# A change to a kernel

A Trainium2 kernel in raw Bass. Each change is traced through the code before it is run; then its result is given, and at the end why.

## The inputs

From the reference program:

~~~python
kernel_name = 'mk_xattn_ffn_d2_seqx_r8_9327f2'
~~~

The reference program's inputs, by name, type and shape:

~~~text
x: float32 [128, 64, 128]
ctx_1024: float32 [128, 64, 128]
L0_xattn_Wq: float32 [128, 128]
L0_xattn_bq: float32 [128]
L0_xattn_Wo: float32 [128, 128]
L0_xattn_bo: float32 [128]
L0_ffn_centroids: float32 [64, 128]
L0_ffn_expert_biases: float32 [64]
L0_ffn_Ws_up: float32 [128, 64]
L0_ffn_Ws_down: float32 [64, 128]
L0_ffn_W_up: float32 [64, 128, 64]
L0_ffn_W_down: float32 [64, 64, 128]
L1_xattn_Wq: float32 [128, 128]
L1_xattn_bq: float32 [128]
L1_xattn_Wk: float32 [128, 128]
L1_xattn_bk: float32 [128]
L1_xattn_Wv: float32 [128, 128]
L1_xattn_bv: float32 [128]
L1_xattn_Wo: float32 [128, 128]
L1_xattn_bo: float32 [128]
L1_ffn_weight: float32 [128, 128]
L1_ffn_ln_gamma: float32 [128]
L1_ffn_ln_beta: float32 [128]
~~~

## The kernel

This version passes the check below. Parts that the changes do not touch are left out, as marked.

~~~python
from contextlib import ExitStack
import numpy as np
import concourse.bass as bass
from concourse import mybir
F32 = mybir.dt.float32
F32R = mybir.dt.float32r
BF16 = mybir.dt.bfloat16
F16 = mybir.dt.float16
I32 = mybir.dt.int32
ALU = mybir.AluOpType
ACT = mybir.ActivationFunctionType
AX = mybir.AxisListType
P = 128
S = 64
D = 128
TILES = 64
H = 16
HD = D // H
E = 64
# ... lines 20 to 27 left out
def at_least(eng, sem, value):
    if isinstance(value, int) and value <= 0:
        return
    eng.wait_ge(sem, value)
# ... lines 32 to 35 left out
def pipeline(eng, count, lag, unroll, step, looped=None):
# ... lines 37 to 39 left out
    looped = count if looped is None else looped
# ... lines 41 to 53 left out
def attention(nc, cst, dram, x, ctxT, x_res, raw, held, norms, routing, shared, sem, n_tiles=TILES):
    peeled = 16
    looped = n_tiles - 16
    pieces = looped // 4 - peeled // 4
    piece = PAIRS * P // pieces
    with ExitStack() as mem:
# ... lines 60 to 64 left out
        mv = sb("a_mv", [P, 2, 2])
        ve = sb("a_ve", [P, 2, 1])
        rstd = sb("a_rstd", [P, 2, 1])
        xn = sb("a_xn", [P, 2, D])
# ... lines 69 to 91 left out
        pj = psum("pj", [P, 4, P])
        pt_in = pj[:, 3, :]
        pj_aff = pj[:, 0:2, :].rearrange("p a (b e) -> p (a b) e", e=E)
        ps = shared[:, :, 0:4 * S].rearrange("p g (h k) -> p g h k", k=S)
# ... lines 96 to 106 left out
        normed = sem("a_normed")
        biased = sem("a_biased")
        turned = sem("a_turned")
# ... lines 110 to 112 left out
        v_out = sem("a_v_out")
# ... lines 114 to 146 left out
        raw_read = sem("a_raw_read")
# ... lines 148 to 162 left out
        with nc.Block() as block:
# ... lines 164 to 206 left out
            def _(dve):
# ... lines 208 to 211 left out
                def aggregate(t, r):
                    wait_apart(dve, stats, 2 * t + 1, idle["dve"])
                    nc.vector.bn_aggr(mv[:, r % 2, :], st[:, r % 2, :]).then_inc(stats, 1)
                def norm(t, r):
                    at_least(dve, rstd_done, 2 * t + 2)
                    at_least(dve, turned, t - 1)
                    nc.vector.tensor_scalar(xn[:, r % 2, :], x_res[:, bass.ds(t, 1), :], mv[:, r % 2, 0:1],
                                            rstd[:, r % 2, :], ALU.subtract, ALU.mult).then_inc(normed, 1)
                def row_max(t, r):
                    at_least(dve, scored, t + 1)
                    nc.vector.tensor_reduce(by_group(mx[:, r % 2, :]), ps, AX.X, ALU.max).then_inc(maxed, 1)
# ... lines 223 to 231 left out
                def scale_out(t, r):
                    at_least(dve, recip, t + 1)
                    at_least(dve, o_turned, t - 1)
                    nc.vector.tensor_tensor(o[:, r % 2], po[:, :, 0:8], rden[:, r % 2, :].unsqueeze(2).to_broadcast([P, H, HD]),
                                            ALU.mult).then_inc(scaled, 1)
# ... lines 237 to 241 left out
                def route(t, r):
                    if not isinstance(t, int):
                        return
                    if t in late:
                        late[t]()
                    if t == 10:
                        at_least(dve, added, 4)
                        norms.take_stats(x_res, 0)
                    if t == 11:
                        norms.aggregate(dve, 0, idle["dve"])
                    if t == looped + 5:
                        routing.top_of(dve, 0)
                    if t == looped + 6:
                        routing.mark(dve, 0, (0, 1))
                    if t == looped + 7:
                        routing.mark(dve, 0, (2, 3))
                    if t == looped + 8:
                        routing.compare(dve, 0)
                    if looped + 9 <= t < looped + 13:
                        routing.invert(dve, 0, t - (looped + 9))
                    if t == looped + 15:
                        routing.add_up(dve, 0)
                        routing.add_eps(dve, 0)
                        routing.normalise(dve, 0)
                order = ((invert_sum, 6), (scale_out, 6), (shift, 4), (norm, 1), (add_out, 6), (stats_of, 0),
                         (aggregate, 0), (route, 0), (row_max, 3))
                turn = in_order(order, n_tiles)
# ... lines 269 to 276 left out
                def weight_mean():
                    dve.wait_ge(w_summed, 1)
                    nc.vector.tensor_scalar(cst["beta"][:], p_beta, 1.0 / (D * D), None, ALU.mult).then_inc(w_chain, 1)
# ... lines 280 to 284 left out
                def weight_round():
                    dve.wait_ge(w_chain, 4)
                    nc.vector.tensor_scalar(cst["wt"][:], wt_raw, wabs[:], 1.5 * 2 ** 23, ALU.mult, ALU.add).then_inc(w_chain, 1)
# ... lines 288 to 294 left out
                def step(t, r):
# ... lines 296 to 309 left out
                    if isinstance(t, int) and t == n_tiles + 1:
                        at_least(dve, norms.normed, 1)
                        norms.take_stats(x_res, 1)
                    if isinstance(t, int) and t == n_tiles + 2:
                        norms.aggregate(dve, 1, idle["dve"])
                nc.vector.memset(cst["ones"][:], 1.0)
# ... lines 316 to 321 left out
                pipeline(dve, n_tiles, peeled, 4, step, looped)
            @block.gpsimd
            def _(pool):
# ... lines 325 to 330 left out
                def expand(t, k):
                    at_least(pool, qk_out, t + 1)
                    at_least(pool, scored, t - 1)
                    nc.gpsimd.tensor_tensor(kx[:, k], qkT[:, k, 1].unsqueeze(2).to_broadcast([P, 2, 4, S]),
                                            cst["hmask"][:].unsqueeze(1).unsqueeze(3).to_broadcast([P, 2, 4, S]),
                                            ALU.mult).then_inc(keys, 1)
                def low_part(t, k):
                    cols = bass.ds((t // 4 - peeled // 4) * piece + (k % 2) * (piece // 2), piece // 2)
                    wait_apart(pool, high, t + k + 1, idle["pool"])
                    nc.gpsimd.tensor_tensor(cst[("wul", "wdl")[k // 2]][:, cols], raw[:, k // 2, cols],
                                            cst[("wuh", "wdh")[k // 2]][:, cols].bitcast(F32), ALU.subtract).then_inc(raw_read, 1)
                def step(t, r):
# ... lines 343 to 348 left out
                    if live(t, 3, n_tiles):
# ... lines 350 to 360 left out
                    if isinstance(t, int) and t == looped + 4:
                        routing.ends(pool, nc.gpsimd, "pool", 0)
                    if isinstance(t, int) and t == looped + 5:
                        routing.fourth_powers(pool, nc.gpsimd, "pool", 0, (0,))
                    if isinstance(t, int) and t == looped + 6:
                        routing.fourth_powers(pool, nc.gpsimd, "pool", 0, (1,))
                    if isinstance(t, int) and t == looped + 7:
                        routing.denominator(pool, nc.gpsimd, "pool", 0)
                    if isinstance(t, int) and t == looped + 8:
                        routing.low_part(pool, 0, 0)
                    if isinstance(t, int) and t == looped + 13:
                        routing.weigh_all(pool, nc.gpsimd, "pool", 0)
                    if isinstance(t, int) and t == looped + 14:
                        routing.weigh_top(pool, nc.gpsimd, "pool", 0)
                    if live(t, 0, n_tiles):
                        at_least(pool, stats, 2 * t + 2)
                        wait_apart(pool, normed, t - 1, idle["pool"])
                        nc.gpsimd.tensor_scalar(ve[:, r % 2, :], mv[:, r % 2, 1:2], 1e-5, None, ALU.add).then_inc(rstd_done, 1)
                        at_least(pool, rstd_done, 2 * t + 1)
                        nc.gpsimd.tensor_tensor(rstd[:, r % 2, :], ve[:, r % 2, :], cst["mhalf"][:], ALU.pow).then_inc(rstd_done, 1)
                    if live(t, 5, n_tiles):
                        at_least(pool, normed, t - 4)
                        nc.gpsimd.tensor_tensor(x_res[:, bass.ds(t - 5, 1), :], x_res[:, bass.ds(t - 5, 1), :],
                                                cst["boe"][:].unsqueeze(1), ALU.add).then_inc(biased, 1)
                    if isinstance(t, int) and t == looped + 16:
                        routing.gates_of(pool, nc.gpsimd, "pool", 0)
                def part(level):
                    return cst["ident"][0:3, level:level + 1]
                def bias_high():
                    pool.wait_ge(tables_landed, 16 * len(tables))
                    pool.wait_ge(o_bias_out, 1)
                    nc.gpsimd.tensor_scalar(braw[:, 0:2, :], braw[:, 0:2, :], float(S), None, ALU.mult).then_inc(parts, 1)
                    pool.wait_ge(parts, 1)
# ... lines 394 to 399 stand in the diff
                def bias_middle():
                    pool.wait_ge(parts, 4)
                    nc.gpsimd.tensor_copy(bpart[:], braw).then_inc(parts, 1)
                    pool.wait_ge(parts, 5)
                    nc.gpsimd.tensor_tensor(braw, braw, bpart[:], ALU.subtract).then_inc(parts, 1)
                def bias_add():
                    pool.wait_ge(parts, 6)
                    nc.gpsimd.tensor_scalar(bpart[:], bpart[:], part(1), None, ALU.mult).then_inc(parts, 1)
# ... lines 408 to 410 left out
                def bias_low():
                    pool.wait_ge(parts, 8)
                    nc.gpsimd.tensor_scalar(bpart[:], braw, part(2), None, ALU.mult).then_inc(parts, 1)
# ... lines 414 to 416 left out
                bias_parts = {looped: bias_high, looped + 1: bias_rest, looped + 2: bias_first, looped + 3: bias_middle,
                              looped + 9: bias_add, looped + 10: bias_add_on, looped + 11: bias_low, looped + 12: bias_low_on}
                pipeline(pool, n_tiles, peeled, 4, step, looped)
# ... lines 420 to 422 left out
            def _(act):
# ... lines 424 to 431 left out
                def probs_out(t, r):
                    at_least(act, p_turned, 2 * t + 1)
                    at_least(act, weighed, t - 1)
                    nc.scalar.copy(pT[:, r % 2, 0:4], ppT[:, 0:4, :]).then_inc(p_out, 1)
                def probs_out_on(t, r):
                    at_least(act, p_turned, 2 * t + 2)
                    nc.scalar.copy(pT[:, r % 2, 4:8], ppT[:, 4:8, :]).then_inc(p_out, 1)
                def turned_copy(t, r):
                    at_least(act, turned, t + 1)
                    at_least(act, projected, t - 3)
                    nc.scalar.copy(xcT[:, r % 4, 0, :], pt_in).then_inc(turned_out, 1)
                    if isinstance(t, int) and t == looped:
                        act.wait_ge(raw_read, looped - peeled)
                    if isinstance(t, int) and looped <= t < looped + 2:
                        routing.pair_out(pj, t - looped)
                    if isinstance(t, int) and t == looped + 2:
                        routing.affinities_out(act, pj_aff, 0)
                def o_copy(t, r):
                    at_least(act, o_turned, t + 1)
                    at_least(act, wo_done, t - 1)
                    nc.scalar.copy(oT[:, r % 2], po_turned).then_inc(o_out, 1)
                def qk_copy(t, r):
                    at_least(act, projected, t + 1)
                    at_least(act, scored, t - 1)
                    nc.scalar.activation(qkT[:, r % 2].rearrange("p i b q -> p i (b q)"), pj[:, 0:2, :], ACT.Identity,
                                         bias=cst["bqc"][:]).then_inc(qk_out, 1)
                def v_copy(t, r):
# ... lines 459 to 461 left out
                    for b in range(2):
                        for d in range(2):
                            ins = nc.scalar.copy(vx[64 * d:64 * d + 64, r % 4, :, b, d, 0:8],
                                                 pj[64 * b:64 * b + 64, 2, :].rearrange("p (a c d) -> p a c d", c=2, d=8)[:, :, d, :])
                    ins.then_inc(v_out, 1)
                def exponent(t, r):
                    at_least(act, shifted, t + 1)
                    nc.scalar.activation(prob[:, r % 2], prob[:, r % 2], ACT.Exp).then_inc(exped, 1)
                act.sem_inc(high, peeled)
                def high_part(t, k):
                    if isinstance(t, int):
                        return
                    if k == 0:
                        at_least(act, raw_landed, 16 * 10)
                    cols = bass.ds(((t - k) // 4 - peeled // 4) * piece + (k % 2) * (piece // 2), piece // 2)
                    nc.scalar.copy(cst[("wuh", "wdh")[k // 2]][:, cols], raw[:, k // 2, cols]).then_inc(high, 1)
                order = ((high_part, 0), (turned_copy, 2), (probs_out, 5), (o_copy, 6), (probs_out_on, 5), (exponent, 4), (qk_copy, 2),
                         (v_copy, 2))
                turn = in_order(order, n_tiles)
                def step(t, r):
                    turn(t, r)
                    if isinstance(t, int) and t == n_tiles + 2:
                        routing.gates_copy(act, pj, 0)
                    if isinstance(t, int) and t == n_tiles + 4:
                        act.wait_ge(preset_dve, 1)
                        nc.scalar.activation(warm[:], cst["mhalf"][:], ACT.Silu)
# ... lines 488 to 493 stand in the diff
                    if isinstance(t, int) and t == 0:
                        pe.wait_ge(masked, 1)
                    if isinstance(t, int) and t == 2:
                        pe.wait_ge(w_chain, 1)
                        nc.tensor.matmul(p_beta, cst["ones"][:], wabs[:], start=True, stop=True).then_inc(w_summed, 1)
                    for half in range(2):
                        for b in range(2):
                            for g in range(4):
                                rows = slice(32 * g, 32 * g + 32)
                                nc.tensor.matmul(ps[64 * b:64 * b + 64, g, :, 32 * half:32 * half + 32],
                                                 cst["maskq"][rows, half, 64 * b:64 * b + 64], cst["maskk"][rows],
                                                 start=(half == 0), stop=False)
                    for g in range(4):
                        rows = slice(32 * g, 32 * g + 32)
                        for b in range(2):
# ... lines 509 to 518 stand in the diff
                def turn_probs_on(t, r):
                    at_least(pe, p_out, 2 * t)
                    for j in range(4, 8):
                        ins = nc.tensor.transpose(ppT[:, j, :], prob[:, r % 2, 2 * j:2 * j + 2].rearrange("p a k -> p (a k)"),
# ... lines 523 to 538 stand in the diff
                    at_least(pe, turned_out, t + 1)
                    at_least(pe, loaded[r % 4], (t // 4) * 32 + 32 if isinstance(t, int) else (t - r % 4) * 8 + 32)
                    if isinstance(t, int) and looped <= t < looped + 3:
                        pe.wait_ge((routing.half_out, routing.turned_out, routing.aff_out)[t - looped], 1)
                    nc.tensor.matmul(pj[:, 0:2, :], cst["Wq"][:], xcT[:, r % 4], start=True, stop=True)
                    nc.tensor.matmul(pj[:, 2, :], xcT[:, r % 4, 1, :], cst["Wq"][:], start=True, stop=True).then_inc(projected, 1)
                def weigh(t, r):
                    if isinstance(t, int) and t == n_tiles - 2:
                        pe.wait_ge(shifted, n_tiles)
                        pe.wait_ge(raw_read, looped - peeled)
                        pe.wait_ge(routing.x_low, 1)
                        up_ahead(nc, cst, routing, shared, range(0, 2))
                    if isinstance(t, int) and t == n_tiles - 1:
                        up_ahead(nc, cst, routing, shared, range(4, 6))
                    at_least(pe, p_out, 2 * t + 2)
                    at_least(pe, v_out, t + 1)
# ... lines 555 to 560 left out
                def out_project(t, r):
                    if isinstance(t, int) and t == n_tiles - 2:
                        up_ahead(nc, cst, routing, shared, range(2, 4))
                    if isinstance(t, int) and t == n_tiles - 1:
# ... lines 565 to 567 left out
                    if isinstance(t, int) and t == n_tiles - 1:
                        up_ahead(nc, cst, routing, shared, range(11, 12))
                order = ((weigh, 6), (turn_probs, 5), (turn_in, 2), (turn_probs_on, 5), (turn_o, 6), (project, 2),
                         (out_project, 6), (scores, 3))
                turn = in_order(order, n_tiles)
                def step(t, r):
                    if isinstance(t, int) and t == 0:
                        pe.wait_ge(preset_dve, 1)
# ... lines 576 to 581 stand in the diff
                        pe.wait_ge(w_out, 1)
                        nc.tensor.matmul(p_bias, bv1col[:].to_broadcast([P, 3]), cst["w1T"][:, 3, :], start=True, stop=False)
                        nc.tensor.matmul(p_bias, cst["ones"][0:1, 0:3], bo1row[:], start=False, stop=True).then_inc(o_bias_made, 1)
# ... lines 585 to 587 left out
                    if isinstance(t, int) and t == 2:
# ... lines 589 to 591 left out
                        nc.tensor.matmul(ppT[:, 0, :], cst["ones"][0:1, :], borow[:], start=False, stop=True)
                        nc.tensor.transpose(ppT[:, 1, 0:E], cent[:], cst["ident"][0:E, 0:E]).then_inc(bias_made, 1)
                    if isinstance(t, int) and t == 3:
                        pe.wait_ge(weights_landed, 16 * len(late_weights))
# ... lines 596 to 604 stand in the diff
        self.nc = nc
        sb = lambda name, shape: mem.enter_context(nc.sbuf_tensor(name, shape, F32))
        self.st = sb("r_st", [P, 4, 6])
        self.mv = sb("r_mv", [P, 4, 2])
# ... lines 609 to 611 left out
        self.xn = sb("r_xn", [P, 4, D])
# ... lines 613 to 615 left out
        self.normed = sem("r_normed")
# ... lines 617 to 620 left out
    def aggregate(self, dve, c, idle):
        wait_apart(dve, self.stats, 2 * c + 1, idle)
        for j in range(4):
            ins = self.nc.vector.bn_aggr(self.mv[:, j, :], self.st[:, j, :])
# ... lines 625 to 629 left out
    def roots(self, pool, half, c, idle):
        ops = self.nc.gpsimd
        wait_apart(pool, self.stats, 2 * c + 2, idle)
        ops.tensor_scalar(self.ve[:], self.mv[:, :, 1], 1e-5, None, ALU.add).then_inc(self.rstd_done, 1)
        wait_apart(pool, self.rstd_done, 2 * c + 1, idle)
        ops.tensor_tensor(self.rstd[:], self.ve[:], half[:].to_broadcast([P, 4]), ALU.pow).then_inc(self.rstd_done, 1)
    def centre(self, x_res, c):
        ops = self.nc.gpsimd
        ops.tensor_tensor(self.xc[:], x_res[:, bass.ds(c * 4, 4), :], self.mv[:, :, 0:1].to_broadcast([P, 4, D]),
                          ALU.subtract).then_inc(self.centred, 1)
    def scale(self, pool, c, idle):
# ... lines 641 to 643 left out
        ops.tensor_tensor(self.xn[:], self.xc[:], self.rstd[:].unsqueeze(2).to_broadcast([P, 4, D]), ALU.mult).then_inc(self.normed, 1)
class Routing:
    SPREAD = 4
    def __init__(self, nc, mem, sem, cst, raw, norms):
        self.nc, self.cst, self.norms = nc, cst, norms
# ... lines 649 to 680 left out
        self.turned = sem("r_turned")
# ... lines 682 to 690 left out
        self.powers = sem("r_powers")
        self.summed = sem("r_summed")
        self.inverted = sem("r_inverted")
        self.weighed = sem("r_weighed")
        self.added_up = sem("r_added_up")
        self.normaliser = sem("r_normaliser")
        self.gates = sem("r_gates")
        self.g_turned = sem("r_g_turned")
        self.g_out = sem("r_g_out")
        self.stored = sem("r_stored")
        self.spread = [sem(f"r_spread{k}") for k in range(self.SPREAD)]
        self.idle = {e: sem(f"r_idle_{e}") for e in ("dve", "act", "pool", "sp", "pe")}
    def turn_in(self, pe, pt, c):
        at_least(pe, self.norms.normed, c + 1)
        at_least(pe, self.g_out, c)
        for j in range(4):
            ins = self.nc.tensor.transpose(pt[:, j, :], self.norms.xn[:, j, :], self.cst["ident"][:])
        ins.then_inc(self.turned, 1)
    def turn_pair(self, pt, k):
        for j in range(2):
            ins = self.nc.tensor.transpose(pt[:, j, :], self.norms.xn[:, 2 * k + j, :], self.cst["ident"][:])
        if k == 1:
            ins.then_inc(self.turned, 1)
    def pair_out(self, pt, k):
        self.nc.scalar.copy(self.xs[:, 2 * k:2 * k + 2, :], pt[:, 0:2, :])
        ins = self.nc.scalar.copy(self.xh[:, 0, 256 * k:256 * k + 256], pt[:, 0:2, :].rearrange("p j t -> p (j t)"))
        ins.then_inc((self.half_out, self.turned_out)[k], 1)
    def await_turned(self, eng, c):
        wait_apart(eng, self.turned, c + 1, self.idle["pool"])
    def turned_copy(self, act, pt, c):
        at_least(act, self.turned, c + 1)
        self.nc.scalar.copy(self.xs, pt[:])
    def high_part(self, act, pt, b):
        self.nc.scalar.copy(self.xh[:, b, :], pt[:].rearrange("p j t -> p (j t)")).then_inc(self.turned_out, 1)
# ... lines 725 to 728 left out
    def affinities(self, pe, pt_aff, c):
        at_least(pe, self.turned_out, c + 1)
        for j in range(4):
            ins = self.nc.tensor.matmul(pt_aff[:, j, :], self.xs[:, j, :], self.cst["centT"][:], start=True, stop=True)
        ins.then_inc(self.affine, 1)
    def affinities_out(self, act, pt_aff, c):
        at_least(act, self.affine, c + 1)
        self.nc.scalar.copy(self.aff, pt_aff)
        self.nc.scalar.activation(self.th, pt_aff, ACT.Tanh, scale=0.125).then_inc(self.aff_out, 1)
    def ends(self, eng, ops, name, c):
# ... lines 739 to 742 left out
        ops.tensor_scalar(self.uv[:, 1], self.th, -1.0, 1.0, ALU.mult, ALU.add).then_inc(self.powers, 1)
    def fourth_powers(self, eng, ops, name, c, times=(0, 1)):
        for k in times:
            wait_apart(eng, self.powers, 3 * c + 1 + k, self.idle[name])
            ops.tensor_tensor(self.uv, self.uv, self.uv, ALU.mult).then_inc(self.powers, 1)
# ... lines 748 to 767 left out
        ins = self.nc.vector.reciprocal(self.gate[:, tile, :], self.den[:, tile, :])
# ... lines 769 to 773 left out
    def weigh_all(self, eng, ops, name, c):
        wait_apart(eng, self.inverted, c + 1, self.idle[name])
        ops.tensor_tensor(self.w_all, self.uv[:, 0], self.gate, ALU.mult).then_inc(self.weighed, 1)
    def weigh_top(self, eng, ops, name, c):
        wait_apart(eng, self.compared, c + 1, self.idle[name])
        wait_apart(eng, self.weighed, 2 * c + 1, self.idle[name])
        ops.tensor_tensor(self.w_top, self.w_all, self.chosen, ALU.mult).then_inc(self.weighed, 1)
# ... lines 781 to 786 left out
    def normalise(self, dve, c):
        wait_apart(dve, self.added_up, 2 * c + 2, self.idle["dve"])
        self.nc.vector.reciprocal(self.wrec, self.wsum_e).then_inc(self.normaliser, 1)
    def gates_of(self, eng, ops, name, c):
        wait_apart(eng, self.normaliser, c + 1, self.idle[name])
        ops.tensor_tensor(self.cw, self.w_top, self.wrec.unsqueeze(2).to_broadcast([P, 4, E]), ALU.mult).then_inc(self.gates, 1)
    def turn_gates(self, pe, pt, c):
        wait_apart(pe, self.gates, c + 1, self.idle["pe"])
        wait_apart(pe, self.aff_out, c + 1, self.idle["pe"])
        for j in range(4):
            ins = self.nc.tensor.transpose(pt[0:E, j, :], self.cw[:, j, :], self.cst["ident"][:])
        ins.then_inc(self.g_turned, 1)
    def gates_copy(self, act, pt, c):
        at_least(act, self.g_turned, c + 1)
        at_least(act, self.stored, 16 * c)
        self.nc.scalar.copy(self.cwF, pt[0:E]).then_inc(self.g_out, 1)
# ... lines 803 to 818 left out
def experts(nc, cst, x_res, norms, routing, entry, y_mean, y_rstd, shared, sem, chunks=TILES // 4):
# ... lines 820 to 824 left out
    with ExitStack() as mem:
# ... lines 826 to 837 left out
        py = psum("e_py", [P, 512])
        pt = psum("e_pt", [P, 4, P])
        pt_aff = pt[:, 0:2, :].rearrange("p a (b e) -> p (a b) e", e=E)
# ... lines 841 to 872 left out
        with nc.Block() as block:
            @block.gpsimd
            def _(pool):
# ... lines 876 to 878 left out
                def y_root(c):
                    after(y_stats, 2 * c + 2)
                    nc.gpsimd.tensor_scalar(y_ve[:], y_mv[:, :, 1:2], 1e-5, None, ALU.add).then_inc(y_eps, 1)
                    nc.gpsimd.tensor_tensor(y_mean[:, bass.ds(c * 4, 4)], y_mv[:, :, 0], cst["ones"][:, 0:4],
                                            ALU.mult).then_inc(y_rooted, 1)
# ... lines 884 to 943 left out
            def _(dve):
# ... lines 945 to 963 left out
                def step(n, r, chunk):
                    i = r % GROUPS
                    if live(n, 0, turns) and i < FULL:
# ... lines 967 to 971 left out
                        nc.vector.tensor_tensor(flat(m[r % 3][:]), flat(pu[r % 3]), flat(gt[i % SPREAD]), ALU.mult).then_inc(gated, 1)
# ... lines 973 to 1057 left out
            def _(pe):
# ... lines 1059 to 1061 left out
                        ins = nc.tensor.transpose(pt[:, j, :], yT[:, j * P:(j + 1) * P], cst["ident"][:])
# ... lines 1063 to 1082 left out
                def step(n, r, chunk):
# ... lines 1084 to 1104 left out
                    if i == 13 and exists(c + 1):
                        wait_apart(pe, y_added, c, idle["pe"])
                        routing.turn_gates(pe, pt, c + 1)
# ... lines 1108 to 1111 left out
def dft_tables():
    f = np.concatenate([np.arange(S // 2 + 1), np.arange(1, S // 2)])
    second = np.arange(S) > S // 2
    angle = 2 * np.pi * np.outer(f, np.arange(S)) / S
    cos, sin = np.cos(angle), np.sin(angle)
    weight = np.where((f == 0) | (f == S // 2), 1.0, 2.0)[:, None] / S
    sign = np.where(second, -1.0, 1.0)[:, None]
    alone = ((f == 0) | (f == S // 2))[:, None]
    rows = lambda m: np.kron(np.eye(2), m).reshape(2, S, P).transpose(1, 0, 2).reshape(P, P)
# ... lines 1121 to 1126 left out
class Entry:
    def __init__(self, nc, held, ctx, sem):
        self.nc, self.ctx = nc, ctx
        self.cin = held[:, 0:1024].rearrange("p (r j d) -> p r j d", r=4, j=2)
        self.xn = held[:, 1024:1536].rearrange("p (r j d) -> p r j d", r=2, j=2)
        self.yT = held[:, 1536:2048]
        self.loaded = [sem(f"n_loaded{r}") for r in range(4)]
        self.normed = sem("n_normed")
    def load(self, sp, n):
        sp.dma_start(self.cin[:, n % 4], self.ctx[2 * n:2 * n + 2].rearrange("a p d -> p a d")).then_inc(self.loaded[n % 4], 16)
    def norm_in(self, x_res, y_mean, y_rstd, n):
        for j in range(2):
            t = 2 * n + j
            ins = self.nc.vector.tensor_scalar(self.xn[:, n % 2, j], x_res[:, t, :], y_mean[:, t:t + 1], y_rstd[:, t:t + 1],
                                               ALU.subtract, ALU.mult)
        ins.then_inc(self.normed, 1)
    def transforms(self, shared, n):
        return shared[:, n % 2].rearrange("p (j i d) -> p j i d", j=2, i=2)
    def transform(self, pe, cst, pf, n):
        pe.wait_ge(self.normed, n + 1)
        pe.wait_ge(self.loaded[n % 4], 16 * (n // 4 + 1))
        for j in range(2):
            for i, src in enumerate((self.xn[:, n % 2, j], self.cin[:, n % 4, j])):
                ins = self.nc.tensor.matmul(pf[:, j, i, :], src, cst["dft"][:, 0:P], start=True, stop=True)
        return ins
def tail(nc, cst, entry, x_res, y_mean, y_rstd, xnT, amax, shared, sem):
    N = TILES // 2
    STEPS = N + 14
    SLOTS = 8
    APART = 8
    DRAINED = N - 10
    G = 8
    EXT = S + TOP - DELAYS
    LAST = slice(TILES - 4, TILES)
    LAST_GROUP = N // 4 - 1
    CHAIN_STEP = N + 3
    BY_DVE = (0, 2, 4, 6)
    cin, xn = entry.cin, entry.xn
    with ExitStack() as mem:
# ... lines 1166 to 1175 left out
        e = sb("l_e", [P, 2, S])
        w = sb("l_w", [P, 2, S])
# ... lines 1178 to 1184 left out
        mv = sb("l_mv", [P, 2, 2, 2])
        ve = sb("l_ve", [P, 2, 2])
        rstd = sb("l_rstd", [P, 2, 2])
        neg = sb("l_neg", [P, 2, 2])
# ... lines 1189 to 1196 left out
        py = psum("l_py", [P, 2, D])
        pt = psum("l_pt", [P, 2, P])
# ... lines 1199 to 1201 left out
        loaded, normed = entry.loaded, entry.normed
# ... lines 1203 to 1229 left out
        ready = sem("l_ready")
# ... lines 1231 to 1238 left out
        def on(s, lag):
            return 0 <= s - lag < N
        def group(s, lag):
            return (s - lag) // 4 if s >= lag and (s - lag) % 4 == 0 and (s - lag) // 4 < N // 4 else None
        def gated(n, i):
            slot, k = n % SLOTS, n % 4
            return nc.gpsimd.tensor_tensor(rr[:, n % 2, i].rearrange("p j (h d) -> p j h d", d=HD),
                                           qkv[:, slot, :, 3, :].rearrange("p j (h d) -> p j h d", d=HD),
                                           cf[:, (n // 4) % 2, i, 2 * k:2 * k + 2, :].unsqueeze(3).to_broadcast([P, 2, H, HD]), ALU.mult)
        with nc.Block() as block:
            @block.sync
            def _(sp):
                for n in range(4, N):
# ... lines 1252 to 1254 left out
            def _(pool):
                for s in range(STEPS):
                    if on(s, 3):
# ... lines 1258 to 1260 left out
                        nc.gpsimd.tensor_tensor(pp[:, n % 2], qkv[:, n % SLOTS, :, 1, :].unsqueeze(1).to_broadcast([P, 2, 2, D]),
                                                qkv[:, n % SLOTS, :, 0:4:2, :].rearrange("p j c d -> p c j d"),
                                                ALU.mult).then_inc(products, 1)
                    if on(s, 9):
# ... lines 1265 to 1267 left out
                        gated(n, 0)
                        gated(n, 1).then_inc(mixed, 1)
# ... lines 1270 to 1280 stand in the diff
                        nc.gpsimd.tensor_scalar(y_ve[:], y_mv[:, :, 1], 1e-5, None, ALU.add).then_inc(y_rooted, 1)
                        nc.gpsimd.tensor_tensor(y_mean[:, LAST], y_mv[:, :, 0], cst["ones"][:, 0:4], ALU.mult).then_inc(y_rooted, 1)
                        pool.wait_ge(y_rooted, 2)
# ... lines 1284 to 1286 left out
            def _(dve):
# ... lines 1288 to 1292 left out
                def shift(g):
                    dve.wait_ge(top, g + 1)
                    nc.vector.tensor_tensor(e[:], ext[:, :, 0:S], m8[:, :, TOP - DELAYS:TOP - DELAYS + 1].to_broadcast([P, 2, S]),
# ... lines 1296 to 1301 left out
                def choose(g):
                    dve.wait_ge(marked, g + 1)
                    at_least(dve, w_turned, g)
                    nc.vector.tensor_tensor(w[:], rep[:, :, 0:S], ext[:, :, 0:S], ALU.not_equal).then_inc(chosen, 1)
                def keep(g):
                    dve.wait_ge(chosen, g + 1)
                    dve.wait_ge(exped, g + 1)
                    nc.vector.tensor_tensor(w[:], w[:], e[:], ALU.mult).then_inc(kept, 1)
# ... lines 1310 to 1315 left out
                def scale(g):
                    dve.wait_ge(recip, g + 1)
                    nc.vector.tensor_tensor(w[:], w[:], wrec[:].unsqueeze(2).to_broadcast([P, 2, S]), ALU.mult).then_inc(weights, 1)
# ... lines 1319 to 1322 left out
                def next_in(n):
                    if not 2 <= n < N:
                        return
                    if n == N - 2:
# ... lines 1327 to 1335 left out
                for s in range(STEPS):
# ... lines 1337 to 1344 left out
                    if on(s, 11):
# ... lines 1346 to 1359 left out
                    if on(s, 11):
# ... lines 1361 to 1365 left out
                        ins.then_inc(stats, 1)
                        dve.wait_ge(stats, 2 * n + 1)
                        for j in range(2):
# ... lines 1369 to 1376 stand in the diff
                        add_up(g)
                        invert_sum(g)
                        scale(g)
                    if on(s, 4) and s != CHAIN_STEP:
# ... lines 1381 to 1387 left out
                    if s == CHAIN_STEP - 1:
                        sum_up(N - 1)
                    if on(s, 13) and s - 13 < DRAINED:
                        n = s - 13
                        dve.wait_ge(z_turned, n + 1)
                        nc.vector.tensor_scalar(xnT[:, 2 * n * P:2 * (n + 1) * P], pt[:].rearrange("p j t -> p (j t)"),
                                                cst["ln_gamma"][:], cst["ln_beta"][:], ALU.mult, ALU.add).then_inc(z_out, 1)
                        largest(n)
                    if on(s, 14) and s - 14 >= DRAINED:
# ... lines 1397 to 1400 left out
                    if s == 4:
                        dve.wait_ge(y_added, 1)
                        nc.vector.memset(ext[:, :, S:], SENTINEL).then_inc(preset, 1)
# ... lines 1404 to 1412 left out
            def _(act):
                for s in range(STEPS):
# ... lines 1415 to 1423 left out
                    if on(s, 1) and s - 1 not in BY_DVE:
# ... lines 1425 to 1429 left out
                    def exponent(k):
# ... lines 1431 to 1437 left out
                    if k is not None and k != LAST_GROUP:
                        exponent(k)
                    if s == CHAIN_STEP:
                        exponent(LAST_GROUP)
                    if on(s, 10):
                        n = s - 10
                        act.wait_ge(inverted, n + 1)
                        at_least(act, o_projected, n - 1)
# ... lines 1446 to 1464 stand in the diff
                        at_least(act, products, n - SLOTS + 1)
                        for tiles in ((0, 1), (1, 2)) if n < APART else ((0, 2),):
# ... lines 1467 to 1469 left out
                            nc.scalar.copy(qkv[S:, n % SLOTS, some, 0, :], pq[0:S, some, 1, :])
                            nc.scalar.copy(qkv[0:S, n % SLOTS, some, 0, :], pq[S:, some, 1, :]).then_inc(q_out, tiles[1] - tiles[0])
            @block.tensor
            def _(pe):
                def correlate(k):
# ... lines 1475 to 1479 left out
                    for i in range(2):
                        ins = nc.tensor.matmul(ext[:, :, 0:S], sums[:, k % 2, i, :], cst["idft_corr"][:, i * P:i * P + P],
                                               start=(i == 0), stop=(i == 1))
                    ins.then_inc(correlated, 1)
                def turn_weights(g):
                    pe.wait_ge(weights, g + 1)
                    at_least(pe, w_out, g)
                    nc.tensor.transpose(pw, w[:].rearrange("p b d -> p (b d)"), cst["ident"][:]).then_inc(w_turned, 1)
# ... lines 1488 to 1493 left out
                def stay_busy(count):
                    for _ in range(count):
                        nc.tensor.matmul(pf[0][:, 0, 0, :], cst["ident"][:], cst["ident"][:], start=True, stop=True)
                for s in range(STEPS):
                    if on(s, 11):
# ... lines 1499 to 1514 left out
                    if on(s, 1):
# ... lines 1516 to 1521 left out
                    if s == 1:
                        for j in range(4):
                            ins = nc.tensor.transpose(pd[:, j, :], entry.yT[:, j * P:(j + 1) * P], cst["ident"][:])
                        ins.then_inc(y_turned, 1)
                    if on(s, 10):
# ... lines 1527 to 1536 left out
                    if on(s, 13):
# ... lines 1538 to 1541 left out
                        for j in range(2):
                            ins = nc.tensor.transpose(pt[:, j, :], zn[:, n % 2, j, :], cst["ident"][:])
# ... lines 1544 to 1546 left out
                    if on(s, 2):
# ... lines 1548 to 1559 left out
def ternary(nc, cst, x_res, xnT, amax, out, shared, sem):
    CHUNKS = TILES // 4
    BY_DVE = (0, 1, 5, 9, 13)
    with ExitStack() as mem:
# ... lines 1564 to 1571 left out
        py = [shared[:, i].rearrange("p (j d) -> p j d", j=4) for i in range(4)]
# ... lines 1573 to 1582 left out
        with nc.Block() as block:
            @block.vector
            def _(dve):
                nc.vector.tensor_reduce(gcol[:], amax[:], AX.X, ALU.max).then_inc(chain, 1)
                dve.wait_ge(chain, 1)
                nc.vector.tensor_scalar(diag[:], cst["ident"][:], gcol[:], None, ALU.mult).then_inc(chain, 1)
# ... lines 1589 to 1592 left out
                nc.vector.tensor_scalar(bound[:, 0:1], gall[:], edge, None, ALU.mult)
                nc.vector.tensor_scalar(bound[:, 1:2], gall[:], -edge, None, ALU.mult).then_inc(chain, 1)
# ... lines 1595 to 1601 left out
                def add_rows(c, first, last, product):
                    nc.vector.scalar_tensor_tensor(res[:, c, first:last].rearrange("p j d -> p (j d)"),
                                                   product.rearrange("p j d -> p (j d)"), cst["beta"][:],
                                                   x_res[:, 4 * c + first:4 * c + last, :].rearrange("p j d -> p (j d)"),
                                                   ALU.mult, ALU.add).then_inc(summed, 1)
# ... lines 1607 to 1621 left out
            def _(pe):
                def stay_busy(count):
                    for _ in range(count):
                        nc.tensor.matmul(py[3][:, 0, :], cst["ident"][:], cst["ident"][:], start=True, stop=True)
                stay_busy(2)
                pe.wait_ge(chain, 2)
                nc.tensor.matmul(pg[:, 0:P], cst["ones"][:], diag[:], start=True, stop=True).then_inc(across, 1)
# ... lines 1629 to 1671 left out
def two_layers(nc, d, out):
    with ExitStack() as mem:
        def sb(name, shape, dt=F32):
            return mem.enter_context(nc.sbuf_tensor(name, shape, dt))
        def sem(name):
            return mem.enter_context(nc.semaphore(name))
# ... lines 1678 to 1686 left out
        cst = {name: sb(name, shape, dt) for name, (shape, dt) in shapes.items()}
# ... lines 1688 to 1695 left out
        shared = mem.enter_context(nc.psum_tensor("shared", [P, 4, 512], F32))
# ... lines 1697 to 1707 left out
        ternary(nc, cst, x_res, xnT2, amax, out.rearrange(rows, p=2), shared, sem)
# ... lines 1709 to 1735 left out
~~~

## The check

Each version is built for the chip and then run in the instruction-level simulator with its race detector on. The run must end, and the outputs must be finite and agree with the reference within bounds. A version can fail by a data race, a semaphore race, a deadlock, NaN or inf, wrong values, a read of memory that it has not written, or a refusal by the build. The simulator fills memory that was never written with NaN and refuses most reads of bytes that still belong to an earlier tile. The race detector takes semaphore waits and drains, with what follows from them, as order. Queue order serves between TensorE's matmuls and transposes, except in the row-tile case below; on another engine it does not order a compute instruction's write after an earlier compute instruction's read, whatever the distance. It also counts as data races, when nothing orders them, two engines on one PSUM bank and 32-partition quadrant, reads included; two matmuls from different row tiles of one tiling mode into one bank and quadrant; and two Pool instructions in which different Q7 cores both read or both write the same 16 partitions, the cores being counted from each operand's start partition. A wait on an engine's compute instruction covers its earlier compute instructions. Most reads of SBUF or PSUM bytes last written under another tensor's name are refused, padding included.

## Change 1, to the kernel above

~~~diff
--- before.py
+++ after.py
@@ -394,6 +394,7 @@
                     nc.gpsimd.tensor_copy(bpart[:], braw).then_inc(parts, 1)
                 def bias_rest():
                     pool.wait_ge(parts, 2)
+                    pool.wait_ge(normed, looped + 1)
                     nc.gpsimd.tensor_tensor(braw, braw, bpart[:], ALU.subtract).then_inc(parts, 1)
                 def bias_first():
                     nc.gpsimd.tensor_scalar(cst["bias3"][0:3], bpart[:], part(0), None, ALU.mult).then_inc(parts, 1)
@@ -488,6 +489,8 @@
                 pipeline(act, n_tiles, peeled, 4, step, looped)
             @block.tensor
             def _(pe):
+                def stay_warm():
+                    nc.tensor.matmul(ps[:, 0, 0, :], cst["ones"][:], cst["ones"][:, 0:S], start=True, stop=True)
                 def scores(t, r):
                     at_least(pe, shifted, t)
                     at_least(pe, keys, t + 1)
@@ -509,10 +512,24 @@
                             ins = nc.tensor.matmul(ps[64 * b:64 * b + 64, g], qkT[rows, r % 2, 0, b], kx[rows, r % 2, b],
                                                    start=False, stop=True)
                     ins.then_inc(scored, 1)
+                def with_chunk(t):
+                    return isinstance(t, int) and looped <= t < looped + 3
+                def turn_tile(t, r):
+                    at_least(pe, normed, t + 1)
+                    at_least(pe, v_out, t)
+                    if isinstance(t, int) and looped <= t < looped + 2:
+                        routing.turn_pair(pj, t - looped)
+                    if isinstance(t, int) and t == looped + 2:
+                        routing.affinities(pe, pj_aff, 0)
+                    nc.tensor.transpose(pt_in, xn[:, r % 2, :], cst["ident"][:]).then_inc(turned, 1)
+                    if isinstance(t, int) and t < 2:
+                        stay_warm()
                 def turn_probs(t, r):
                     at_least(pe, exped, t + 1)
                     at_least(pe, p_out, 2 * t - 1)
                     for j in range(4):
+                        if j == 2 and with_chunk(t + 3):
+                            turn_tile(t + 3, (r + 3) % 4)
                         ins = nc.tensor.transpose(ppT[:, j, :], prob[:, r % 2, 2 * j:2 * j + 2].rearrange("p a k -> p (a k)"),
                                                   cst["ident"][:])
                     ins.then_inc(p_turned, 1)
@@ -523,16 +540,14 @@
                                                   cst["ident"][:])
                     ins.then_inc(p_turned, 1)
                 def turn_in(t, r):
-                    at_least(pe, normed, t + 1)
-                    at_least(pe, v_out, t)
-                    if isinstance(t, int) and looped <= t < looped + 2:
-                        routing.turn_pair(pj, t - looped)
-                    if isinstance(t, int) and t == looped + 2:
-                        routing.affinities(pe, pj_aff, 0)
-                    nc.tensor.transpose(pt_in, xn[:, r % 2, :], cst["ident"][:]).then_inc(turned, 1)
+                    if not with_chunk(t):
+                        turn_tile(t, r)
                 def turn_o(t, r):
                     if isinstance(t, int) and t == n_tiles - 1:
                         up_ahead(nc, cst, routing, shared, range(6, 9))
+                    if isinstance(t, int) and t == n_tiles - 4:
+                        pe.wait_ge(v_out, n_tiles)
+                        routing.turn_gates(pe, pj, 0)
                     at_least(pe, scaled, t + 1)
                     nc.tensor.transpose(po_turned, o[:, r % 2].rearrange("p h d -> p (h d)"), cst["ident"][:]).then_inc(o_turned, 1)
                 def project(t, r):
@@ -576,6 +591,7 @@
                         for k in range(WARMING):
                             nc.tensor.matmul(ps[:, k % 4, 0:2].rearrange("p h k -> p (h k)"), cst["ones"][:], cst["ones"][:],
                                              start=True, stop=True)
+                        stay_warm()
                         pe.wait_ge(first_landed, 16 * len(first))
                     if isinstance(t, int) and t == 5:
                         pe.wait_ge(bias_out, 1)
@@ -596,9 +612,6 @@
                         for k in range(4):
                             ins = nc.tensor.transpose(ppT[:, 4 + k, :], w1[:, k, :], cst["ident"][:])
                         ins.then_inc(w_turned, 1)
-                    if isinstance(t, int) and t == n_tiles + 2:
-                        pe.wait_ge(v_out, n_tiles)
-                        routing.turn_gates(pe, pj, 0)
                 pipeline(pe, n_tiles, peeled, 4, step, looped)
 class ChunkNorm:
     def __init__(self, nc, mem, sem):
@@ -1270,11 +1283,12 @@
                     lag = 11 if s < CHAIN_STEP else 12
                     if on(s, lag) and s != CHAIN_STEP:
                         n = s - lag
-                        pool.wait_ge(ready, n + 1)
+                        pool.wait_ge(ready, 2 * n + 1)
                         at_least(pool, z_normed, n - 1)
                         nc.gpsimd.tensor_tensor(rstd[:, n % 2], ve[:, n % 2], cst["mhalf"][:].to_broadcast([P, 2]),
                                                 ALU.pow).then_inc(rooted, 1)
                         pool.wait_ge(rooted, 2 * n + 1)
+                        pool.wait_ge(ready, 2 * n + 2)
                         nc.gpsimd.tensor_tensor(offset[:, n % 2], neg[:, n % 2], rstd[:, n % 2], ALU.mult).then_inc(rooted, 1)
                     if s == 6:
                         pool.wait_ge(y_stats, 2)
@@ -1369,8 +1383,8 @@
                             ins = nc.vector.bn_aggr(mv[:, n % 2, j, :], st[:, n % 2, j, :])
                         ins.then_inc(stats, 1)
                         dve.wait_ge(stats, 2 * n + 2)
-                        nc.vector.tensor_scalar(neg[:, n % 2], mv[:, n % 2, :, 0], -1.0, None, ALU.mult)
                         nc.vector.tensor_scalar(ve[:, n % 2], mv[:, n % 2, :, 1], 1e-3, None, ALU.add).then_inc(ready, 1)
+                        nc.vector.tensor_scalar(neg[:, n % 2], mv[:, n % 2, :, 0], -1.0, None, ALU.mult).then_inc(ready, 1)
                     if g is not None:
                         choose(g)
                         keep(g)
@@ -1446,19 +1460,25 @@
                         nc.scalar.copy(oT[:, n % 2], po[:]).then_inc(o_out, 1)
                     if g is not None:
                         factors_out()
-                    if on(s, 12):
-                        n = s - 12
+                    def normalise(n):
                         act.wait_ge(rooted, 2 * n + 2)
                         at_least(act, z_turned, n - 1)
                         for j in range(2):
                             ins = nc.scalar.activation(zn[:, n % 2, j, :], x_res[:, 2 * n + j, :], ACT.Identity,
                                                        bias=offset[:, n % 2, j:j + 1], scale=rstd[:, n % 2, j:j + 1])
                         ins.then_inc(z_normed, 1)
-                    if on(s, 13) and s - 13 >= DRAINED:
-                        n = s - 13
+                    def stretch(n):
                         act.wait_ge(z_turned, n + 1)
                         nc.scalar.activation(xnT[:, 2 * n * P:2 * (n + 1) * P], pt[:], ACT.Identity,
                                              bias=cst["ln_beta"][:], scale=cst["ln_gamma"][:]).then_inc(z_out, 1)
+                    if on(s, 12) and s - 12 == N - 1:
+                        stretch(N - 2)
+                        normalise(N - 1)
+                    else:
+                        if on(s, 12):
+                            normalise(s - 12)
+                        if on(s, 13) and s - 13 >= DRAINED:
+                            stretch(s - 13)
                     if on(s, 2):
                         n = s - 2
                         at_least(act, mixed, n - SLOTS + 1)
~~~

### Trace

1. Hunks in diff order.
- `bias_rest` (Pool): a second wait, `normed >= looped + 1`.
- PE: new `stay_warm`, a matmul into `ps[:, 0, 0, :]`, which is bank 0 of `shared`, columns 0–63, all quadrants.
- PE: the body of `turn_in` becomes `turn_tile`. For tiles looped..looped+2 it runs inside `turn_probs` before j = 2, otherwise in `turn_in`. `stay_warm` follows for t < 2. Touches `pj`, `ppT`, `turned`, `p_turned`.
- PE: `turn_gates` moves from step n_tiles+2 into `turn_o(n_tiles-4)`.
- PE step 0: one `stay_warm` after the warming matmuls.
- Tail Pool and DVE: `ready` counts two per n, and `ve` is written before `neg`.
- Tail ACT: for the last n, `stretch(N-2)` precedes `normalise(N-1)`.

2. Constants: TILES = 64, so looped = 48. Steps from 48 on have an integer `t`. N = 32, CHAIN_STEP = 35, DRAINED = 22, STEPS = 46.

3. `bias_rest` is keyed at looped+1 = 49, so it waits for `normed` ≥ 49. That is `norm(48)`, lag 1, in DVE step 49. Can it wait on Pool itself? `norm(48)` needs `rstd_done >= 98`, which Pool gives in step 48 (`live(t, 0)`, two increments per tile), and `turned >= 47`, which is tile 46, PE step 48. Before `norm` in DVE step 49 stand `invert_sum(43)`, `scale_out(43)` and `shift(45)`. `scale_out(43)` reads `po`, so it needs `weigh(43)`, first on PE in step 49. That follows PE step 48, whose `scores(45)` needs `keys >= 46`, which is `expand(45)` at Pool step 48 (`live(t, 3)`). `weigh(43)` needs `p_out >= 88`, from ACT step 48. `row_max(46)`, which depends on Pool step 49's `expand(46)`, stands last in DVE step 49, after `norm`. None of these needs Pool step 49. The `late` table and the exact place of the bias parts in the Pool step are left out; the printed lines form no cycle. Only DVE increments `normed`, so no other increment can meet the wait.

4. `stay_warm` operands: `ones` serves as [P, P] already (`WARMING` uses `cst["ones"][:]` on both sides). lhsT [128,128] with rhs [128,64] gives [128,64], and `ps[:, 0, 0, :]` is [P, S] with S = 64. That is 256 bytes within one 2 KiB bank. `pe.wait_ge(preset_dve, 1)` in step 0 orders the `ones` memset before it.

5. Can `stay_warm` destroy scores or meet a DVE read of bank 0? `turn_in` has lag 2, so t = 0, 1 run in PE steps 2 and 3. `scores` has lag 3, and `scores(0)` stands in step 3 after `turn_in(1)`. So all three calls precede the first score written. `row_max(0)` waits `scored >= 1`, which comes later still; a wait on that PE instruction covers the earlier matmuls. `p_beta` is written in `scores(2)`, step 5. No printed reader of `shared` runs that early.

6. Does the start flag matter? `stay_warm` sets bits in bank 0. `scores` opens with `start=(half == 0)` for every b and g, and the Trainium skill's PSUM page says a first matmul clears the bits of the whole bank in its quadrants. Half 1 then overwrites its columns, and the later key products add. The ones-sums left in columns 0–63 cannot survive: the mask matmuls of half 0 and 1 write every column of `ps`.

7. Row tiles: `stay_warm` uses all 128 rows, the mask matmuls 32 rows at `32 * g`. Bank 0 gets g = 0 only. A whole-array matmul and a 32-row one are not two row tiles of one tiling mode, so PE queue order serves. The skill's TensorE page states that matmuls start and end in program order. The `WARMING` matmuls use the same full form in these banks.

8. `turn_probs` runs at lag 5 and `turn_in` at lag 2, so `turn_tile(t + 3)` is the tile `turn_in` has in the same step. `with_chunk(t + 3)` holds for t = 45, 46, 47, in steps 50, 51, 52, all integer. Slot: r of lag 5 plus 3 is r of lag 2, so `xn[:, r % 2]` matches. In the hardware loop `t + 3` is not an int, so the old path is taken. Each tile is turned exactly once and `turned` keeps its order.

9. Does `p_turned` being delayed behind `turn_tile` deadlock? Step 50: `turn_tile(48)` waits `normed >= 49` (DVE step 49) and `v_out >= 48` (`v_copy(47)`, ACT step 49). ACT step 50 runs `turned_copy(48)` before `probs_out(45)`, and `turned` now comes sooner than `p_turned`. It also waits `raw_read >= 32`, which the Pool loop pieces give. No ACT step-50 work is needed by PE beforehand. Step 52: `affinities` waits `turned_out >= 1`, given by `pair_out(pj, 1)` in ACT step 51. It closes.

10. Are `pj` columns free for the earlier `turn_pair`? `v_out >= 48` covers `qk_copy(47)` and all ACT reads before it. In step 51 `v_out >= 49` covers `pair_out(pj, 0)`, which stood in ACT step 50; in step 52 `v_out >= 50` covers the second pair. `turn_pair` carries no wait on `norms.normed`; Pool produces that xn for chunk 0 (stats at t = 10, 11), and the `keys` waits PE took later cover earlier Pool work if it is queued before step 48. The Pool lines for it are left out. The move itself puts it ahead of only two transposes and `turn_probs_on` in the same step, behind the same counts.

11. `ppT` transposes j = 2, 3 now follow matmuls into `pj`; the transposes do not accumulate, so interleaving with another tensor leaves their values alone. Their wait on `p_out` stands before j = 0.

12. `turn_gates` now runs in `turn_o(60)`, step 66, the step it had before. `v_out >= 64` comes from `v_copy(63)`, ACT step 65. `gates` comes from Pool step 64, after DVE step 63. ACT step 66 has `o_copy(60)` waiting on `o_turned >= 61`, behind `turn_gates` on PE; neither gates nor `v_out` 64 needs ACT step 66. `gates_copy` runs after `turn` in ACT step 66. The last `pj` writer otherwise is `project(63)`, step 65, earlier on PE, so nothing overwrites the gates. The removed waits are the ones that moved, and they are taken earlier, so later PE code keeps them.

13. `ready`: n = 0: `ve` gives 1, `neg` gives 2. Pool waits 1 for the power and 2 for `offset`. n = 31: 63 and 64. The DVE queue is in order, so count 2n+1 is `ve`'s. Any reuse wait stands above both writes, and no printed wait lay between them, so the swap leaves it covering both. A further use of `ready` in omitted lines cannot be told; both printed waits were converted.

14. ACT end: step 43 has s - 12 = 31, so `stretch(30)` then `normalise(31)`. `stretch(30)` waits `z_turned >= 31`, PE step 43's transpose of zn 30, normalised in ACT step 42; `pt` was freed by `stretch(29)` in step 42. Nothing there needs `normalise(31)`. `normalise(31)` then waits `rooted >= 64`: Pool step 43, `z_normed >= 30`, done. Step 42 does `normalise(30)`, `stretch(29)`; step 44 falls to the else branch and does `stretch(31)`. Counts of `z_out` and `z_normed` keep their order.

15. Weighing: no fault is found. The riskiest new access is `stay_warm` into the score bank, closed by `scores(0)` standing after `turn_in(1)` in step 3 and by `start=(half == 0)`. The riskiest wait is `normed >= looped + 1`, closed by `norm` standing before `row_max` in the DVE order. Doubt remains over omitted lines. The forecast is that the version passes.

Verdict before the run: it passes the check (chance of passing: 84 in 100).

### Result

The version passed the check.

## Why change 1 passed

A near version failed with a data race:

~~~text
PsumBankConflict: PSUM bank conflict (core 0): Activation READ(pj) and the earlier PE WRITE(pj) both use PSUM bank 4, partitions 0-31, and nothing orders them: the earlier instruction is PE instruction #2469 and engine Activation is only synchronized with PE instructions through #2466.
Prior Instruction I-4001 :  PE Matmult wait:S[a_v_out]>=48 out=[dt.float32@pj_set+384:[[512, 128], [1, 128]]] in=[dt.float32@ident_set:[[128, 128], [1, 128]], dt.float32@a_xn_set:[[256, 128], [1, 128]]] start_tensor_calc=True stop_tensor_calc=True is_transpose=True tile_size=(128, 128) tile_position=(0, 0)  update:S[a_turned]++1
[cut]
~~~

From that version to this one (the hunks that bear on the fault; one other is left out):

~~~diff
--- before.py
+++ after.py
@@ -438,15 +438,14 @@
                     at_least(act, p_turned, 2 * t + 2)
                     nc.scalar.copy(pT[:, r % 2, 4:8], ppT[:, 4:8, :]).then_inc(p_out, 1)
-                def routed_copy(t, r):
-                    if isinstance(t, int) and t == looped:
-                        act.wait_ge(raw_read, looped - peeled)
-                    if isinstance(t, int) and looped <= t < looped + 2:
-                        routing.pair_out(act, pj, t - looped)
-                    if isinstance(t, int) and t == looped + 2:
-                        routing.affinities_out(act, pj_aff, 0)
                 def turned_copy(t, r):
                     at_least(act, turned, t + 1)
                     at_least(act, projected, t - 3)
                     nc.scalar.copy(xcT[:, r % 4, 0, :], pt_in).then_inc(turned_out, 1)
+                    if isinstance(t, int) and t == looped:
+                        act.wait_ge(raw_read, looped - peeled)
+                    if isinstance(t, int) and looped <= t < looped + 2:
+                        routing.pair_out(pj, t - looped)
+                    if isinstance(t, int) and t == looped + 2:
+                        routing.affinities_out(act, pj_aff, 0)
                 def o_copy(t, r):
                     at_least(act, o_turned, t + 1)
@@ -478,5 +477,5 @@
                     cols = bass.ds(((t - k) // 4 - peeled // 4) * piece + (k % 2) * (piece // 2), piece // 2)
                     nc.scalar.copy(cst[("wuh", "wdh")[k // 2]][:, cols], raw[:, k // 2, cols]).then_inc(high, 1)
-                order = ((high_part, 0), (routed_copy, 2), (turned_copy, 2), (probs_out, 5), (o_copy, 6), (probs_out_on, 5), (exponent, 4), (qk_copy, 2),
+                order = ((high_part, 0), (turned_copy, 2), (probs_out, 5), (o_copy, 6), (probs_out_on, 5), (exponent, 4), (qk_copy, 2),
                          (v_copy, 2))
                 turn = in_order(order, n_tiles)
@@ -514,17 +513,22 @@
                                                    start=False, stop=True)
                     ins.then_inc(scored, 1)
-                def route(t):
+                def with_chunk(t):
+                    return isinstance(t, int) and looped <= t < looped + 3
+                def turn_tile(t, r):
+                    at_least(pe, normed, t + 1)
+                    at_least(pe, v_out, t)
                     if isinstance(t, int) and looped <= t < looped + 2:
-                        pe.wait_ge(v_out, t)
                         routing.turn_pair(pj, t - looped)
                     if isinstance(t, int) and t == looped + 2:
-                        pe.wait_ge(v_out, t)
                         routing.affinities(pe, pj_aff, 0)
+                    nc.tensor.transpose(pt_in, xn[:, r % 2, :], cst["ident"][:]).then_inc(turned, 1)
+                    if isinstance(t, int) and t < 2:
+                        stay_warm()
                 def turn_probs(t, r):
                     at_least(pe, exped, t + 1)
                     at_least(pe, p_out, 2 * t - 1)
                     for j in range(4):
-                        if j == 2:
-                            route(t + 3)
+                        if j == 2 and with_chunk(t + 3):
+                            turn_tile(t + 3, (r + 3) % 4)
                         ins = nc.tensor.transpose(ppT[:, j, :], prob[:, r % 2, 2 * j:2 * j + 2].rearrange("p a k -> p (a k)"),
                                                   cst["ident"][:])
@@ -537,9 +541,6 @@
                     ins.then_inc(p_turned, 1)
                 def turn_in(t, r):
-                    at_least(pe, normed, t + 1)
-                    at_least(pe, v_out, t)
-                    nc.tensor.transpose(pt_in, xn[:, r % 2, :], cst["ident"][:]).then_inc(turned, 1)
-                    if isinstance(t, int) and t < 2:
-                        stay_warm()
+                    if not with_chunk(t):
+                        turn_tile(t, r)
                 def turn_o(t, r):
                     if isinstance(t, int) and t == n_tiles - 1:
@@ -723,7 +723,7 @@
         for j in range(2):
             ins = self.nc.tensor.transpose(pt[:, j, :], self.norms.xn[:, 2 * k + j, :], self.cst["ident"][:])
-        ins.then_inc((self.pair_turned, self.turned)[k], 1)
-    def pair_out(self, act, pt, k):
-        act.wait_ge((self.pair_turned, self.turned)[k], 1)
+        if k == 1:
+            ins.then_inc(self.turned, 1)
+    def pair_out(self, pt, k):
         self.nc.scalar.copy(self.xs[:, 2 * k:2 * k + 2, :], pt[:, 0:2, :])
         ins = self.nc.scalar.copy(self.xh[:, 0, 256 * k:256 * k + 256], pt[:, 0:2, :].rearrange("p j t -> p (j t)"))
~~~

The easiest place to break is PSUM bank 4, which holds all of `pj`: [P, 4, 128] fp32 is 2048 bytes per partition, one bank. `turn_pair` and `affinities` write its first columns and `pt_in` is its last 128. ACT may therefore read the pair only when PE has finished the `pt_in` transpose as well, unless PE waits for that read before it issues the transpose.

Here `turn_tile` issues the pair and then, next, `nc.tensor.transpose(pt_in, ...).then_inc(turned, 1)`. ACT reads through `turned_copy`, whose `at_least(act, turned, t + 1)` stands before `pair_out`. That wait covers the transpose and every PE instruction before it. On the other side, `project` waits for `routing.half_out`, `turned_out` or `aff_out` before it writes `pj`.

The near version issued only the pair early and left the `pt_in` transpose in `turn_in`. For the first pair, ACT's `routed_copy` waited, of PE's semaphores, on `pair_turned` alone. The message fits: ACT was synchronized through PE #2466, likely the pair's last transpose; two `ppT` transposes follow, and #2469 writes `pj_set+384` while ACT reads `pj`. Different columns do not help. The deciding rule, in the message and the Trainium skill's PSUM page alike, is that two engines must be ordered per bank and quadrant. The skill reports the collision as a real hardware error.

The trace in hindsight. Steps 8 to 10 carry the region that mattered, but no step asks whether ACT's `pair_out` can meet the `pt_in` write in the same bank, and the `half_out` wait in `project` is not cited. Step 15 names `stay_warm` as riskiest instead.

Step 10 is false in "ahead of only two transposes and `turn_probs_on`": `turn_in` already stood before `turn_probs_on` in `order`, so the move passes only the j = 2 and 3 transposes. Step 13 is inexact in "both printed waits were converted": the diff converts the one printed wait, `ready` at `n + 1`, and adds the second.

Steps 3, 9, 10 and 13 lean partly on left-out lines: the bias placement, `raw_read`, the chunk norm, and other uses of `ready`. The pass settles those doubts for the simulator.

To carry over. When PE work on a shared PSUM bank is moved earlier, check that the reading engine's wait covers the last PE write to that bank before the read, including writes to other columns.
